# A change to a kernel

A Trainium2 kernel in raw Bass. Each change is traced through the code before it is run; then its result is given, and at the end why.

## The inputs

From the reference program:

~~~python
kernel_name = 'mk_seq_postln_d1_jaxref_r4_01a5a1'
~~~

The reference program's inputs, by name, type and shape:

~~~text
L0_attn_x: float32 [8, 512, 256]
L0_attn_Wkqv: float32 [4, 256, 768]
L0_attn_Wm1: float32 [4, 256, 512]
L0_attn_bm1: float32 [4, 512]
L0_attn_Wm2: float32 [4, 256, 256]
L0_attn_bm2: float32 [4, 256]
L0_attn_gn_g: float32 [4, 256]
L0_attn_gn_b: float32 [4, 256]
L0_attn_Wf1: float32 [4, 256, 512]
L0_attn_bf1: float32 [4, 512]
L0_attn_Wf2: float32 [4, 512, 256]
L0_attn_bf2: float32 [4, 256]
L0_attn_ln_g: float32 [4, 256]
L0_attn_ln_b: float32 [4, 256]
L0_ffn_Wr: float32 [256, 8]
L0_ffn_br: float32 [8]
L0_ffn_W1: float32 [8, 256, 1024]
L0_ffn_b1: float32 [8, 1024]
L0_ffn_W2: float32 [8, 1024, 256]
L0_ffn_b2: float32 [8, 256]
~~~

## The kernel

This version passes the check below. Parts that the changes do not touch are left out, as marked.

~~~python
from contextlib import ExitStack
import concourse.bass as bass
from concourse import mybir
F32 = mybir.dt.float32
F32R = mybir.dt.float32r
ALU = mybir.AluOpType
ACT = mybir.ActivationFunctionType
AX = mybir.AxisListType
P = 128
EPS = 1e-5
THRESH = 1e-9
DMA = 16
# ... lines 13 to 18 left out
        self.it, self.base, self.layer = it, base, layer
def network(nc, x, Wkqv, Wm1, bm1, Wm2, bm2, gn_g, gn_b, Wf1, bf1, Wf2, bf2, ln_g, ln_b,
            Wr, br, W1, b1, W2, b2, score_floor, out, h_store, folded, gate_rows, prepared):
    B, S, D = x.shape
    L = Wkqv.shape[0]
    DC = D // P
    TB = S // P
    MC = Wm1.shape[2] // P
    FC = Wf1.shape[2] // P
    SLOTS = 2
    A_, B_ = 0, 1
    PAIRS = B // SLOTS
    STEPS = L * PAIRS
    U = 4
    LC = 2 * MC + 4 * DC
    assert (DC, TB, MC, FC, U) == (2, 4, 4, 4, 4)
    LO = [0, P, 2 * P, 3 * P]
    SPANS, end = {}, 0
    for name, width in (("qk", DC * D), ("vm", DC * MC * P), ("m2", DC * D), ("f1", DC * FC * P), ("f2", FC * D)):
# ... lines 38 to 60 left out
    with ExitStack() as ctx:
        def sb(name, shape, dt=F32):
            return ctx.enter_context(nc.sbuf_tensor(name, shape, dt))
        def sem(name):
            return ctx.enter_context(nc.semaphore(name))
# ... lines 66 to 75 left out
        floor = sb("floor", [P, TB])
# ... lines 77 to 81 left out
        lc_bm1, lc_bm2, lc_gg = ([c[:, a:b] for c in lc] for a, b in ((0, 4), (4, 6), (6, 8)))
        lc_gb, lc_bf1, lc_bf2 = ([c[:, a:b] for c in lc] for a, b in ((8, 10), (10, 14), (14, 16)))
        den = slot_tiles("den", [P, 2, TB])
# ... lines 85 to 97 left out
        rstd = [sb(f"m_rstd{n}", [P, TB]) for n in range(2)]
# ... lines 99 to 104 left out
        KB = 1024
        HEAD, TAIL_A = 60 * KB + 256, 14 * KB
        RAW, FOLDED, PLAIN = 0, 16 * KB, 28 * KB
        WORK = [48 * KB + s * (HEAD + TAIL_A) for s in range(SLOTS)]
# ... lines 109 to 111 left out
        base = nc.sbuf_base
        arena = sb("arena", [P, (ENDING + 4 * KB) // 4])
        def place(name, shape, at, dt=F32):
# ... lines 115 to 128 left out
        h_in = [place(f"h_in{s}", [P, TB, D], WORK[s]) for s in range(SLOTS)]
        h_sp = [halves("h_sp", s, [P, TB, D + 2], WORK[s] + 4 * KB) for s in range(SLOTS)]
        hT_sp = [halves("hT_sp", s, [P, DC, S], WORK[s] + 12 * KB + 256) for s in range(SLOTS)]
        tu_sp = [halves("tu_sp", s, [P, DC, S], WORK[s] + 20 * KB + 256) for s in range(SLOTS)]
        ry_sp = [halves("ry_sp", s, [P, DC, S], WORK[s] + 28 * KB + 256) for s in range(SLOTS)]
        pf_sp = [halves("pf_sp", s, [P, FC, S], WORK[s] + 36 * KB + 256) for s in range(SLOTS)]
        tmp = [place(f"tmp{s}", [P, 4, S], WORK[s] + 52 * KB + 256) for s in range(SLOTS)]
        y = [place(f"y{s}", [P, DC, S], LAST[s]) for s in range(SLOTS)]
        z = [place(f"z{s}", [P, TB, D], LAST[s] + 4 * KB) for s in range(SLOTS)]
        h_out = [place(f"h_out{s}", [P, TB, D], LAST[s] + 8 * KB) for s in range(SLOTS)]
        lnv = [place(f"lnv{s}", [P, 2 * D], LAST[s] + 12 * KB) for s in range(SLOTS)]
        r_tok = [t[:, :, :].rearrange("p c (k d) -> p (c k) d", d=D) for t in y]
        xs, hs = (place(f"m_{n}s", [P, 2, TB, D], RAW + i * 8 * KB) for i, n in enumerate("xh"))
        margin = hs[:, 0, 0:2, :].rearrange("p k d -> p (k d)").rearrange("p (n a b) -> p n a b", n=NB, a=E)
        slots = [place(f"m_w{n}", [P, 2, SPLIT], at, F32R)
                 for n, at in enumerate((WORK[A_] + 8 * KB, FOLDED, PLAIN, LAST[A_]))]
        we_raw = place("we_raw", [P, RAWS, 12 * P], WORK[B_])
        acc = [place(f"m_acc{n}", [P, DC, 2 * S], at) for n, at in enumerate((WORK[A_], WORK[B_] + 50 * KB + 256))]
        t_sum = place("t_sum", [P, 4, S], WORK[A_] + 19 * KB)
        te_hi = [place(f"te_hi{n}", [P, 7, S], at, F32R) for n, at in enumerate((WORK[A_] + 27 * KB, WORK[B_] + 36 * KB + 256))]
        te_lo = [place(f"te_lo{n}", [P, 7, S], at, F32R) for n, at in enumerate((WORK[A_] + 41 * KB, LAST[B_]))]
# ... lines 150 to 154 left out
        gate_bc = [[place(f"gate_bc{n}{t}", [P, S], at) for t, at in enumerate(places)]
                   for n, places in enumerate(((ENDING, ENDING + 2 * KB), (WORK[B_] + 58 * KB + 256, LAST[A_] + 11 * KB)))]
# ... lines 157 to 164 left out
        ps = ctx.enter_context(nc.psum_tensor("ps", [P, 8, 512], F32))
        def bank(s, r):
            return ps[:, 4 * s + r, :]
        GATE, VALUE, OUT, MOMENTS = (1, 3), (2, 0), (1, 2), 3
        def score_bank(s, b):
            return bank(s, (2 + b) % 4)
# ... lines 171 to 186 left out
        s_psum, p_hi, p_lo, p_masked = sems("s_psum"), sems("p_hi"), sems("p_lo"), sems("p_masked")
        r_psum, r_kept, rT_psum = sems("r_psum"), sems("r_kept"), sems("rT_psum")
# ... lines 189 to 193 left out
        y_ready, y_hi, y_lo = sems("y_ready"), sems("y_hi"), sems("y_lo")
        f1_psum, f_ready, f_hi, f_lo = sems("f1_psum"), sems("f_ready"), sems("f_hi"), sems("f_lo")
        f2_psum, z_ready = sems("f2_psum"), sems("z_ready")
        zT_psum, z_kept, h_new = sems("zT_psum"), sems("z_kept"), sems("h_new")
        g_var, g_rstd, z_var, z_rstd = sems("g_var"), sems("g_rstd"), sems("z_var"), sems("z_rstd")
        z_normed, z_gained = sems("z_normed"), sems("z_gained")
        scale_done, gn_done, ln_done = sems("scale_done"), sems("gn_done"), sems("ln_done")
        bank_a, bank_b, bank_d, spare = (ps[:, n, :] for n in range(4))
        def out_bank(j):
            return ps[:, 4 + j, :]
# ... lines 204 to 212 left out
        up_done, s1_ready, sums, relu_ready, hid_ready, hid_used = (
            sem(n) for n in ("up_done", "s1_ready", "sums", "relu_ready", "hid_ready", "hid_used"))
# ... lines 215 to 236 left out
            a = acc[p % 2]
            return {T_B11: a[:, 0, 0:S], T_B21: a[:, 1, 0:S], T_B22: a[:, 1, S:2 * S],
                    T_1: t_sum[:, 0, :], T_2: t_sum[:, 1, :], T_3: t_sum[:, 2, :], T_4: t_sum[:, 3, :]}[m]
        def summed(q, what):
            place = ("second", "low", "third", C22, C21, C12).index(what) + 1
            if q == QUADS:
# ... lines 243 to 249 stand in the diff
                if isinstance(it, int):
                    return Step(it, it * U, layer)
                return Step(it, eng.snap(it * U), layer)
            def within(l, stop):
                with eng.Fori(1, stop) as p:
                    it = eng.snap(l * PAIRS + p)
# ... lines 256 to 267 left out
        def layernorm_out(eng, ops, s, at):
            gain, bias = (lnv[s][:, n * D:(n + 1) * D].unsqueeze(1).to_broadcast([P, TB, D]) for n in range(2))
            eng.wait_ge(lnv_loaded[s], at.layer * (2 * DMA) + 2 * DMA)
            eng.wait_ge(z_normed[s], at.base + U)
            ops.tensor_tensor(out=z[s][:, :, :], in0=z[s][:, :, :], in1=gain, op=ALU.mult).then_inc(z_gained[s], U)
            eng.wait_ge(z_gained[s], at.base + U)
            eng.wait_ge(h_stored[s], at.it * DMA + DMA)
            ops.tensor_tensor(out=h_out[s][:, :, :], in0=z[s][:, :, :], in1=bias, op=ALU.add).then_inc(h_new[s], U)
        @block.sync
        def _(sp):
            def chunks(w):
                return w.rearrange("(c p) n -> p c n", p=P)
            def load_fold_operands(l):
                if l:
                    sp.wait_ge(fold_psum, 3 * l)
                for i, dst in enumerate(raw_kqv):
                    sp.dma_start(dst.rearrange("p (c n) -> p c n", c=DC),
                                 chunks(Wkqv[l][:, i * D:(i + 1) * D])).then_inc(qkv_loaded, DMA)
# ... lines 286 to 297 left out
            def load_lnv(s, l):
                sp.dma_start(lnv[s][:, 0:D], ln_g[bass.ds(l, 1), :].to_broadcast([P, D])).then_inc(lnv_loaded[s], DMA)
                sp.dma_start(lnv[s][:, D:2 * D], ln_b[bass.ds(l, 1), :].to_broadcast([P, D])).then_inc(lnv_loaded[s], DMA)
# ... lines 301 to 369 left out
            sp.dma_start(floor[:, :], score_floor).then_inc(consts_loaded, DMA)
# ... lines 371 to 402 left out
            sp.wait_ge(r_psum[B_], DONE)
# ... lines 404 to 448 left out
        def _(pool):
# ... lines 450 to 455 left out
            for s in range(SLOTS):
                nc.gpsimd.memset(f32(h_sp[s][0][:, :, D:D + 2]), 1.0).then_inc(pool_consts, 1)
                nc.gpsimd.memset(f32(h_sp[s][1][:, :, D:D + 2]), 0.0).then_inc(pool_consts, 1)
# ... lines 459 to 461 left out
            def low_half(lo, full, hi, done, n):
                nc.gpsimd.tensor_tensor(out=lo, in0=full, in1=f32(hi), op=ALU.subtract).then_inc(done, n)
# ... lines 464 to 469 left out
            def mask_scores(s, at, blocks):
                for b in blocks:
                    pool.wait_ge(p_lo[s], at.base + b + 1)
                    hold(pool, pool_held)
                    for half in range(2):
                        part = pf_sp[s][half][:, b, LO[b]:(b + 1) * P]
# ... lines 476 to 478 left out
                    ins.then_inc(p_masked[s], 1)
            def rstd_group(s, at):
                pool.wait_ge(g_var[s], at.base + U)
                nc.gpsimd.tensor_tensor(out=gsm[s][:, 5:6], in0=gsm[s][:, 5:6], in1=neg_half[:, 0:1], op=ALU.pow).then_inc(g_rstd[s], U)
            def layernorm_rstd(s, at):
# ... lines 484 to 486 left out
                nc.gpsimd.tensor_tensor(out=zr[s][:, 1, :], in0=zr[s][:, 0, :], in1=zr[s][:, 1, :], op=ALU.mult).then_inc(z_rstd[s], 2)
# ... lines 488 to 491 left out
            def sum_weights(q):
                s = q % RAWS
                def part(n):
# ... lines 495 to 498 left out
                nc.gpsimd.tensor_tensor(out=we_raw[:, s, 8 * P:10 * P].rearrange("p (n c) -> p n c", n=2),
                                        in0=part(0).unsqueeze(1).to_broadcast([P, 2, P]),
                                        in1=we_raw[:, s, P:3 * P].rearrange("p (n c) -> p n c", n=2),
                                        op=ALU.subtract).then_inc(w_summed, 1)
                pool.wait_ge(w_summed, 3 * q + 1)
                nc.gpsimd.tensor_tensor(out=part(10), in0=part(9), in1=part(1), op=ALU.subtract).then_inc(w_summed, 1)
                pool.wait_ge(w_summed, 3 * q + 2)
                nc.gpsimd.tensor_tensor(out=part(11), in0=part(3), in1=part(10), op=ALU.add).then_inc(w_summed, 1)
            def inverse_root(n):
                pool.wait_ge(var_ready, n + 1)
                nc.gpsimd.tensor_tensor(out=rstd[n % 2][:, :], in0=rstd[n % 2][:, :], in1=neg_half[:, :], op=ALU.pow).then_inc(rstd_ready, 1)
            def low_token(p, m):
# ... lines 511 to 513 left out
                nc.gpsimd.tensor_tensor(out=te_lo[p % 2][:, m, :], in0=moving(p, m), in1=f32(te_hi[p % 2][:, m, :]),
                                        op=ALU.subtract).then_inc(t_split, 1)
            def low_hidden(q, k):
                pool.wait_ge(relu_ready, 4 * q + k + 1)
                nc.gpsimd.tensor_tensor(out=hid_lo[:, k, :], in0=full[:, k, :], in1=f32(hid_hi[:, k, :]),
                                        op=ALU.subtract).then_inc(hid_ready, 1)
# ... lines 520 to 523 left out
            def add_expert(n, j):
# ... lines 525 to 528 left out
                nc.gpsimd.tensor_tensor(out=at, in0=at, in1=out_scaled[:, j, :], op=ALU.add).then_inc(acc_added, 1)
            def body(now, before, seam, last=False):
# ... lines 531 to 558 left out
                mask_scores(B_, now, range(TB))
# ... lines 560 to 607 left out
        def _(act):
# ... lines 609 to 616 left out
            def order_constants():
                act.wait_ge(const_psum, 1)
                row = at = 0
                for c in (bm1, bm2, gn_g, gn_b, bf1, bf2):
                    n = c.shape[1] // P
                    ins = nc.scalar.activation(const_cols[:, :].rearrange("p (l c) -> p l c", l=L)[:, :, at:at + n],
                                               bank(A_, 0)[:, row:row + L * n].rearrange("p (l c) -> p l c", l=L), ACT.Copy)
# ... lines 624 to 626 left out
            def empty_fold(l):
                for i in range(3):
                    act.wait_ge(wt_psum, 3 * l + i + 1)
                    nc.scalar.activation(w_t[:, i, :], bank(B_, i), ACT.Copy).then_inc(wt_ready, 1)
                if l == 1:
                    act.wait_ge(w_lo, split_count("vm", 0))
                elif l > 1:
                    act.wait_ge(fold_stored, (l - 1) * DMA)
                for i, r in enumerate((3, 0, 1)):
                    act.wait_ge(fold_psum, 3 * l + i + 1)
                    nc.scalar.activation(raw[:, i * S:(i + 1) * S], bank(B_, r), ACT.Copy).then_inc(fold_out, 1)
# ... lines 638 to 645 left out
            def high_hT(s, at):
                for c in range(DC):
                    act.wait_ge(hT_psum[s], at.base + 2 * c + 2)
                    nc.scalar.activation(hT_sp[s][0][:, c, :], bank(s, 2 + c), ACT.Copy).then_inc(hT_hi[s], 2)
            def high_h(s, at):
                act.wait_ge(h_loaded[s], at.it * DMA + DMA)
                nc.scalar.activation(h_sp[s][0][:, :, 0:D], h_in[s][:, :, :], ACT.Copy).then_inc(h_hi[s], U)
            def high_t(s, at):
                for c in range(DC):
                    act.wait_ge(t_psum[s], at.base + 2 * c + 2)
                    nc.scalar.activation(tu_sp[s][0][:, c, :], bank(s, 2 + c), ACT.Copy).then_inc(t_hi[s], 2)
            def high_p(s, at, blocks):
                for b in blocks:
                    act.wait_ge(s_psum[s], at.base + b + 1)
# ... lines 660 to 666 stand in the diff
                    act.wait_ge(rT_psum[s], at.base + 2 * c + 2)
                    nc.scalar.activation(ry_sp[s][0][:, c, :], bank(s, 2 + c), ACT.Copy).then_inc(r_hi[s], 2)
            def gate(s, at, c):
                act.wait_ge(lc_ready[s], at.layer + 1)
                act.wait_ge(m_psum[s], at.base + 2 * c + 1)
                nc.scalar.activation(tmp[s][:, 2 + c, :], bank(s, GATE[c]), ACT.Silu,
# ... lines 673 to 676 left out
            def high_y(s, at, c):
                act.wait_ge(y_ready[s], at.base + 2 * c + 2)
                nc.scalar.activation(ry_sp[s][0][:, c, :], y[s][:, c, :], ACT.Copy).then_inc(y_hi[s], 2)
            def gelu(s, at, c):
                act.wait_ge(f1_psum[s], at.base + c + 1)
                nc.scalar.activation(tmp[s][:, c, :], bank(s, c), ACT.Gelu, bias=lc_bf1[s][:, c:c + 1]).then_inc(f_ready[s], 1)
# ... lines 683 to 685 left out
            def hidden(s, at):
                gelu(s, at, 0)
                for c in range(1, FC):
                    gelu(s, at, c)
                    high_f(s, at, c - 1)
            def keep_z(s, at):
                act.wait_ge(h_new[s], at.base + U)
                for i in range(2):
                    act.wait_ge(zT_psum[s], at.base + 2 * i + 2)
                    nc.scalar.activation(z[s][:, 2 * i:2 * i + 2, :].rearrange("p k d -> p (k d)"), bank(s, i),
                                         ACT.Copy).then_inc(z_kept[s], 2)
            def normalise_z(s, at):
                act.wait_ge(z_rstd[s], at.base + U)
                for k in range(TB):
# ... lines 700 to 711 left out
            def keep_xT(p, j):
                t, c = j // 2, j % 2
                src = spare if p else bank(A_, 2 + c)
                if p:
                    act.wait_ge(spare_full, spare_fill(p, "x", j) + 1)
                else:
                    act.wait_ge(ends_psum, j + 1)
                    act.wait_ge(r_psum[A_], DONE)
# ... lines 720 to 734 left out
            def keep_first(q):
                act.wait_ge(up_done, 7 * q + 1)
                if q:
                    act.wait_ge(sums, summed(q - 1, C21))
                nc.scalar.activation(sum1[:, :], bank_a, ACT.Copy).then_inc(s1_ready, 1)
            def relu(q, k):
# ... lines 741 to 745 left out
                else:
                    act.wait_ge(sums, summed(q, k))
# ... lines 748 to 755 left out
                elif k == C12:
# ... lines 757 to 771 left out
            def body(now, before, seam, last=False):
# ... lines 773 to 789 left out
                    keep_z(A_, before)
                else:
                    empty_fold(1)
                high_p(A_, now, range(TB))
                if not before:
                    for name in ("m2", "f1", "f2"):
                        high_weight(name, 0)
# ... lines 797 to 805 stand in the diff
                else:
                    keep_r(A_, now, range(TB))
                    empty_fold(2)
                    high_r(A_, now)
                load_table(ACT.Silu)
                for c in range(DC):
                    gate(A_, now, c)
# ... lines 813 to 818 left out
                if seam:
                    next_high_weight("f1", now.layer, f1_psum[B_], before)
# ... lines 821 to 826 left out
                high_y(A_, now, 0)
                high_p(B_, now, (1,))
                high_y(A_, now, 1)
# ... lines 830 to 833 left out
                high_f(A_, now, FC - 1)
                keep_r(B_, now, range(TB))
# ... lines 836 to 871 left out
            for c in range(DC):
                high_y(B_, LAST_STEP, c)
            high_weights(1)
            hidden(B_, LAST_STEP)
            high_f(B_, LAST_STEP, FC - 1)
# ... lines 877 to 904 left out
        def _(dve):
            def landed(ins, done, value):
                ins.then_inc(done, 1)
                dve.wait_ge(done, value)
            def sub_hi(lo, full, hi, done, n):
                nc.vector.tensor_tensor(out=lo, in0=full, in1=f32(hi), op=ALU.subtract).then_inc(done, n)
            def next_constants(s, l):
                nc.vector.tensor_copy(lc[s][:, :], const_cols[:, bass.ds(l * LC, LC)]).then_inc(lc_ready[s], 1)
            def low_hT(s, at):
                for c in range(DC):
                    dve.wait_ge(hT_hi[s], at.base + 2 * c + 2)
                    sub_hi(hT_sp[s][1][:, c, :], bank(s, 2 + c), hT_sp[s][0][:, c, :], hT_lo[s], 2)
            def low_t(s, at, c):
                dve.wait_ge(t_hi[s], at.base + 2 * c + 2)
                sub_hi(tu_sp[s][1][:, c, :], bank(s, 2 + c), tu_sp[s][0][:, c, :], t_lo[s], 2)
            def low_p(s, at, blocks):
                for b in blocks:
                    dve.wait_ge(p_hi[s], at.base + b + 1)
                    sub_hi(pf_sp[s][1][:, b, LO[b]:S], score_bank(s, b)[:, LO[b]:S], pf_sp[s][0][:, b, LO[b]:S], p_lo[s], 1)
            def low_r(s, at):
                for c in range(DC):
                    dve.wait_ge(r_hi[s], at.base + 2 * c + 2)
                    sub_hi(ry_sp[s][1][:, c, :], bank(s, 2 + c), ry_sp[s][0][:, c, :], r_lo[s], 2)
            def low_u(s, at, c):
                dve.wait_ge(u_hi[s], at.base + 2 * c + 2)
                sub_hi(tu_sp[s][1][:, c, :], tmp[s][:, c, :], tu_sp[s][0][:, c, :], u_lo[s], 2)
# ... lines 931 to 947 stand in the diff
                nc.vector.scalar_tensor_tensor(
                    out=tmp[s][:, c, :], in0=bank(s, VALUE[c]), scalar=lc_bm1[s][:, c:c + 1],
                    in1=tmp[s][:, 2 + c, :], op0=ALU.add, op1=ALU.mult).then_inc(u_ready[s], 2)
            def gated_products(s, at, meanwhile=lambda part: None):
                gated(s, at, 0)
                meanwhile(0)
                low_u(s, at, 0)
                gated(s, at, 1)
                meanwhile(1)
                low_u(s, at, 1)
            def group_parts(s):
                sq, mom, rstd = gsm[s][:, 0:2], gsm[s][:, 2:4], gsm[s][:, 5:6]
                return sq, mom, rstd, gsm[s][:, 6:8], gsm[s][:, 8:10], gsm[s][:, 10:12]
            def groupnorm_in(s, at):
                sq, mom, rstd, gain, off0, off = group_parts(s)
                base = at.it * GN_CHAIN
                for c in range(DC):
                    dve.wait_ge(m2_psum[s], at.base + 2 * c + 2)
                    ins = nc.vector.bn_stats(gstat[s][:, c, :], bank(s, OUT[c]))
                landed(ins, gn_done[s], base + 1)
# ... lines 968 to 970 left out
                landed(ins, gn_done[s], base + 2)
                landed(nc.vector.tensor_tensor(out=gin[s][:, 0:2], in0=gmv[s][:, :, 0], in1=lc_bm2[s], op=ALU.add), gn_done[s], base + 3)
                landed(nc.vector.tensor_tensor(out=sq, in0=gin[s][:, 0:2], in1=gin[s][:, 0:2], op=ALU.mult), gn_done[s], base + 4)
                nc.vector.scalar_tensor_tensor(out=gin[s][:, 2:4], in0=sq, scalar=EPS, in1=gmv[s][:, :, 1],
                                               op0=ALU.add, op1=ALU.add).then_inc(gn_in[s], U)
            def groupnorm_var(s, at):
                sq, mom, rstd, gain, off0, off = group_parts(s)
                base = at.it * GN_CHAIN
                dve.wait_ge(gn_psum[s], at.base + U)
                landed(nc.vector.tensor_reduce(out=mom, in_=bank(s, MOMENTS)[:, 0:4].rearrange("p (q c) -> p q c", c=DC),
# ... lines 981 to 1008 stand in the diff
            def residual(s, at, c):
                dve.wait_ge(f2_psum[s], at.base + 2 * c + 2)
                nc.vector.scalar_tensor_tensor(
                    out=y[s][:, c, :], in0=bank(s, c), scalar=lc_bf2[s][:, c:c + 1], in1=y[s][:, c, :],
                    op0=ALU.add, op1=ALU.add).then_inc(z_ready[s], 2)
            def layernorm_stats(s, at, blocks):
# ... lines 1015 to 1018 left out
            def layernorm_var(s, at):
                base = at.it * LN_CHAIN
                dve.wait_ge(ln_done[s], base + 2)
                hold(dve, dve_held)
                for k in range(TB):
                    ins = nc.vector.bn_aggr(zmv[s][:, k, :], zstat[s][:, k, :])
                landed(ins, ln_done[s], base + 3)
                nc.vector.tensor_scalar(zr[s][:, 1, :], zmv[s][:, :, 0], -1.0, None, ALU.mult)
                nc.vector.tensor_scalar(zr[s][:, 0, :], zmv[s][:, :, 1], EPS, None, ALU.add).then_inc(z_var[s], U)
# ... lines 1028 to 1032 left out
            def low_weights(q):
                dve.wait_ge(w_high, q + 1)
                nc.vector.tensor_tensor(out=we_lo(q), in0=we_raw[:, q % RAWS, P:12 * P], in1=f32(we_hi(q)),
                                        op=ALU.subtract).then_inc(w_split, 1)
            def block_stats(src, n):
                for k in range(TB):
                    ins = nc.vector.bn_stats(stat[n % 2][:, k, :], src(k))
                settled(ins)
            def variance(n):
                s = n % 2
                for k in range(TB):
                    ins = nc.vector.bn_aggr(mv[s][:, k, :], stat[s][:, k, :])
                settled(ins)
                nc.vector.tensor_scalar(rstd[s][:, :], mv[s][:, :, 1], EPS, None, ALU.add).then_inc(var_ready, 1)
            def normalise(dst, src, n, done, blocks=range(TB)):
                s = n % 2
                dve.wait_ge(rstd_ready, n + 1)
                for k in blocks:
                    ins = nc.vector.tensor_scalar(dst(k), src(k), mv[s][:, k, 0:1], rstd[s][:, k:k + 1], ALU.subtract, ALU.mult)
                if TB - 1 in blocks:
# ... lines 1053 to 1057 left out
            def add_retained(p, t):
                if t == 0:
                    dve.wait_ge(xh_loaded, (p + 1) * 4 * DMA)
                settled(nc.vector.tensor_tensor(out=xs[:, t, :, :], in0=xs[:, t, :, :], in1=hs[:, t, :, :], op=ALU.add))
# ... lines 1062 to 1065 left out
            def normalise_x1(p, t, blocks=range(TB)):
                normalise(token_block(t), token_block(t), x_moments(p, t), x1_ready, blocks)
            def sum_tokens(p, n):
                a = acc[p % 2]
                b11, b12, b21, b22 = a[:, 0, 0:S], a[:, 0, S:2 * S], a[:, 1, 0:S], a[:, 1, S:2 * S]
                if n == 0:
# ... lines 1072 to 1075 left out
                    settled(nc.vector.tensor_tensor(out=t_sum[:, 2, :], in0=b12, in1=b22, op=ALU.add))
                elif n == 1:
                    nc.vector.tensor_tensor(out=t_sum[:, 0, :], in0=b12, in1=b11, op=ALU.subtract).then_inc(t_summed, 1)
                elif n == 2:
                    settled(nc.vector.tensor_tensor(out=t_sum[:, 1, :], in0=b11, in1=t_sum[:, 2, :], op=ALU.subtract))
                else:
                    nc.vector.tensor_tensor(out=t_sum[:, 3, :], in0=b21, in1=t_sum[:, 1, :], op=ALU.add).then_inc(t_summed, 3)
# ... lines 1083 to 1086 left out
            def compare_scores(p, part):
                if part == 0:
                    dve.wait_ge(spare_full, spare_fill(p, "logits") + 1)
                    nc.vector.tensor_tensor(out=score[:, :, :], in0=spare[:, 0:NB * E].rearrange("p (n e) -> p n e", e=E),
                                            in1=br_bc[:, :].unsqueeze(1).to_broadcast([P, NB, E]), op=ALU.add).then_inc(spare_free, 1)
                    dve.wait_ge(spare_free, spare_fill(p, "logits") + 1)
                    settled(nc.vector.tensor_reduce(out=top, in_=score[:, :, :], op=ALU.max, axis=AX.X))
                    settled(nc.vector.tensor_tensor(out=score[:, :, :], in0=score[:, :, :], in1=each(top), op=ALU.subtract))
                else:
                    settled(nc.vector.tensor_tensor(out=margin[:, :, :, :], in0=score[:, :, :].unsqueeze(2).to_broadcast([P, NB, E, E]),
                                                   in1=score[:, :, :].unsqueeze(3).to_broadcast([P, NB, E, E]), op=ALU.subtract))
                    settled(nc.vector.scalar_tensor_tensor(out=margin[:, :, :, :], in0=margin[:, :, :, :], scalar=0.0,
                                                          in1=margin[:, :, :, :], op0=ALU.max, op1=ALU.mult))
            def find_support(p, part):
                if part == 0:
                    settled(nc.vector.tensor_reduce(out=work[:, :, :], in_=margin[:, :, :, :], op=ALU.add, axis=AX.X))
                    settled(nc.vector.tensor_scalar(work[:, :, :], work[:, :, :], LEVEL, None, ALU.is_lt))
                    settled(nc.vector.tensor_reduce(out=size, in_=work[:, :, :], op=ALU.add, axis=AX.X))
                    settled(nc.vector.reciprocal(size, size))
                elif part == 1:
                    settled(nc.vector.tensor_tensor(out=work[:, :, :], in0=work[:, :, :], in1=score[:, :, :], op=ALU.mult))
                    settled(nc.vector.tensor_reduce(out=total, in_=work[:, :, :], op=ALU.add, axis=AX.X))
                    settled(nc.vector.tensor_tensor(out=work[:, :, :], in0=work[:, :, :], in1=score[:, :, :], op=ALU.mult))
                    settled(nc.vector.tensor_reduce(out=spread, in_=work[:, :, :], op=ALU.add, axis=AX.X))
                else:
                    settled(nc.vector.tensor_tensor(out=top, in0=total, in1=size, op=ALU.mult))
                    settled(nc.vector.tensor_tensor(out=total, in0=total, in1=top, op=ALU.mult))
                    settled(nc.vector.tensor_tensor(out=spread, in0=total, in1=spread, op=ALU.subtract))
                    nc.vector.scalar_tensor_tensor(out=disc, in0=spread, scalar=LEVEL, in1=size,
                                                   op0=ALU.add, op1=ALU.mult).then_inc(disc_ready, 1)
            def close_gates(p, part):
                if part == 0:
                    dve.wait_ge(root_ready, p + 1)
                    settled(nc.vector.tensor_tensor(out=inverse, in0=inverse, in1=disc, op=ALU.mult))
                    settled(nc.vector.tensor_tensor(out=top, in0=top, in1=inverse, op=ALU.subtract))
                    settled(nc.vector.tensor_tensor(out=work[:, :, :], in0=score[:, :, :], in1=each(top), op=ALU.subtract))
                    settled(nc.vector.scalar_tensor_tensor(out=work[:, :, :], in0=work[:, :, :], scalar=0.0, in1=work[:, :, :],
                                                          op0=ALU.max, op1=ALU.mult))
                else:
                    settled(nc.vector.tensor_reduce(out=total, in_=work[:, :, :], op=ALU.add, axis=AX.X))
                    settled(nc.vector.reciprocal(size, total))
                    settled(nc.vector.tensor_tensor(out=work[:, :, :], in0=work[:, :, :], in1=each(size), op=ALU.mult))
                    if p:
                        dve.wait_ge(spare_full, spare_fill(p - 1, "gates") + 1)
                    nc.vector.scalar_tensor_tensor(out=gates[:, :, :].rearrange("p e n -> p n e"), in0=work[:, :, :], scalar=THRESH,
                                                   in1=work[:, :, :], op0=ALU.is_gt, op1=ALU.mult).then_inc(gates_ready, 1)
            def second_sum(q):
                dve.wait_ge(up_done, 7 * q + 2)
                dve.wait_ge(s1_ready, q + 1)
                if q:
                    dve.wait_ge(sums, summed(q - 1, C12))
                nc.vector.tensor_tensor(out=sum2[:, :], in0=bank_b, in1=sum1[:, :], op=ALU.add).then_inc(sums, 1)
            def third_sum(q):
                dve.wait_ge(up_done, 7 * q + 4)
                nc.vector.tensor_tensor(out=sum3[:, :], in0=bank_b, in1=sum1[:, :], op=ALU.add).then_inc(sums, 1)
            def block_sum(q, k):
# ... lines 1143 to 1145 left out
                dve.wait_ge(sums, summed(q, made))
                if q and k != C12:
                    dve.wait_ge(hid_ready, 3 * (q - 1) + k + 1)
                nc.vector.scalar_tensor_tensor(out=full[:, k, :], in0=src, scalar=b1_col(e, 2 * fp + BLOCK_ROW[k]), in1=other[:, :],
                                               op0=ALU.add, op1=ALU.add).then_inc(sums, 1)
            def low_hidden(q):
                dve.wait_ge(relu_ready, 4 * q + 4)
                nc.vector.scalar_tensor_tensor(out=hid_lo[:, C12, :], in0=full[:, C12, :], scalar=0.0, in1=f32(hid_hi[:, C12, :]),
                                               op0=ALU.max, op1=ALU.subtract).then_inc(sums, 1)
            def gate_out(n, j):
# ... lines 1156 to 1163 left out
                nc.vector.scalar_tensor_tensor(out=out_scaled[:, j, :], in0=out_bank(j), scalar=b2_col(e, j % 2),
                                               in1=gate_bc[n % 2][j // 2][:, :],
                                               op0=ALU.add, op1=ALU.mult).then_inc(out_gated, 1)
            def add_last(n, j):
# ... lines 1168 to 1170 left out
                nc.vector.tensor_tensor(out=at, in0=at, in1=out_scaled[:, j, :], op=ALU.add).then_inc(acc_added, 1)
# ... lines 1172 to 1219 left out
            def body(now, before, seam, last=False):
# ... lines 1221 to 1232 left out
                low_t(A_, now, 0)
                low_t(A_, now, 1)
                if before:
                    groupnorm_in(B_, before)
                low_p(A_, now, (0,))
                if before:
# ... lines 1239 to 1246 stand in the diff
                if seam:
                    dve.wait_ge(lc_ready[A_], now.layer + 1)
                if before:
                    gated_products(A_, now, lambda part: layernorm_stats(A_, before, HALVES[part]))
                    layernorm_var(A_, before)
                    residual(B_, before, 0)
# ... lines 1253 to 1265 left out
                groupnorm_out(A_, now)
                low_p(B_, now, range(TB))
                if before:
                    for blocks in HALVES:
                        layernorm_stats(B_, before, blocks)
                    layernorm_var(B_, before)
# ... lines 1272 to 1278 stand in the diff
                for s in range(SLOTS):
                    next_constants(s, 0)
                    dve.wait_ge(lc_ready[s], 1)
                body(now, None, False)
            def normalise_last(s, at):
                dve.wait_ge(z_rstd[s], at.base + U)
                for k in range(TB):
                    ins = nc.vector.tensor_scalar(z[s][:, k, :], z[s][:, k, :], zr[s][:, 0, k:k + 1], zr[s][:, 1, k:k + 1],
                                                  ALU.mult, ALU.add)
# ... lines 1288 to 1304 left out
            groupnorm_out(B_, LAST_STEP)
# ... lines 1306 to 1313 left out
            for part in range(2):
                compare_scores(0, part)
# ... lines 1316 to 1319 left out
            for w in range(QUADS):
# ... lines 1321 to 1343 left out
                if w == 0:
                    for part in range(3):
                        find_support(0, part)
                if w == 1:
                    for part in range(2):
                        close_gates(0, part)
# ... lines 1350 to 1363 left out
            for t in range(2):
                def block_of(k):
                    return ps[:, 2 * t + k // 2, (k % 2) * D:(k % 2 + 1) * D]
# ... lines 1367 to 1371 left out
        def _(pe):
            def mm3(out, w, x, first, last):
                nc.tensor.matmul(out, w[0], x[0], start=first, stop=False, skip_group_check=True)
                nc.tensor.matmul(out, w[0], x[1], start=False, stop=False, skip_group_check=True)
                return nc.tensor.matmul(out, w[1], x[0], start=False, stop=last, skip_group_check=True)
            def both(pair, *index):
                return [t[index] for t in pair]
            ALL = slice(None)
            def cols(n):
                return slice(n * P, (n + 1) * P)
            pe.wait_ge(pool_consts, 8)
            def fold(l):
# ... lines 1384 to 1386 left out
                for i in range(3):
                    for cc in range(DC):
                        for dh in range(DC):
                            ins = nc.tensor.transpose(bank(B_, i)[:, cc * D + dh * P:cc * D + (dh + 1) * P],
                                                      raw_kqv[i][:, dh * D + cc * P:dh * D + (cc + 1) * P], ident[:, :])
# ... lines 1392 to 1394 left out
                for dh in range(DC):
                    for cc in range(DC):
                        ins = nc.tensor.matmul(bank(B_, 3)[:, dh * D:(dh + 1) * D], wt[:, 1, cc, cols(dh)], wt[:, 0, cc, :],
# ... lines 1398 to 1400 left out
                for dh in range(DC):
                    for cc in range(DC):
                        ins = nc.tensor.matmul(bank(B_, dh), wt[:, 2, cc, cols(dh)], raw_m1[:, cc, :],
                                               start=cc == 0, stop=cc == DC - 1)
                    ins.then_inc(fold_psum, 1)
            def transpose_h(s, at):
                pe.wait_ge(h_loaded[s], at.it * DMA + DMA)
                for c in range(DC):
                    for k in range(TB):
                        ins = nc.tensor.transpose(bank(s, 2 + c)[:, cols(k)], h_in[s][:, k, cols(c)], ident[:, :])
                    ins.then_inc(hT_psum[s], 2)
            def project_t(s, at, c):
                w = weight("qk", DC)
                pe.wait_ge(w_lo, split_count("qk", at.layer))
                for k in range(DC):
                    pe.wait_ge(hT_lo[s], at.base + 2 * k + 2)
                    ins = mm3(bank(s, 2 + c), both(w, ALL, k, cols(c)), both(hT_sp[s], ALL, k), k == 0, k == DC - 1)
                ins.then_inc(t_psum[s], 2)
            def scores(s, at, blocks):
                for b in blocks:
                    q = slice(LO[b], S)
                    if b == 2:
                        pe.wait_ge(z_kept[s], at.base + U)
                    for k in range(DC):
                        pe.wait_ge(t_lo[s], at.base + 2 * k + 2)
                        ins = mm3(score_bank(s, b)[:, q], both(hT_sp[s], ALL, k, cols(b)), both(tu_sp[s], ALL, k, q),
                                  k == 0, k == DC - 1)
# ... lines 1428 to 1438 stand in the diff
                    for c in range(DC):
                        ins = nc.tensor.transpose(bank(s, 2 + c)[:, cols(k)], r_tok[s][:, k, cols(c)], ident[:, :])
                        if k == TB - 1:
                            ins.then_inc(rT_psum[s], 2)
            def gated_projection(s, at):
                w = weight("vm", DC)
                pe.wait_ge(w_lo, split_count("vm", at.layer))
                for r, n in ((GATE[0], DC), (VALUE[0], 0), (GATE[1], DC + 1), (VALUE[1], 1)):
                    for k in range(DC):
                        pe.wait_ge(r_lo[s], at.base + 2 * k + 2)
                        ins = mm3(bank(s, r), both(w, ALL, k, cols(n)), both(ry_sp[s], ALL, k), k == 0, k == DC - 1)
                    ins.then_inc(m_psum[s], 1)
            def out_projection(s, at):
                w = weight("m2", DC)
                pe.wait_ge(w_lo, split_count("m2", at.layer))
                for c in range(DC):
                    for k in range(DC):
                        pe.wait_ge(u_lo[s], at.base + 2 * k + 2)
                        ins = mm3(bank(s, OUT[c]), both(w, ALL, k, cols(c)), both(tu_sp[s], ALL, k), k == 0, k == DC - 1)
                    ins.then_inc(m2_psum[s], 2)
            def group_moments(s, at):
                pe.wait_ge(gn_in[s], at.base + U)
                nc.tensor.matmul(bank(s, MOMENTS)[:, 0:2 * DC], mean_w[:, :], gin[s][:, :], start=True,
                                 stop=True).then_inc(gn_psum[s], U)
            def up_projection(s, at, chunks=range(DC)):
# ... lines 1464 to 1474 stand in the diff
                for k in hidden:
                    pe.wait_ge(f_lo[s], at.base + k + 1)
                    ins = mm3(bank(s, c), both(w, ALL, k, cols(c)), both(pf_sp[s], ALL, k), k == 0, k == FC - 1)
                if k == FC - 1:
                    ins.then_inc(f2_psum[s], 2)
            def transpose_z(s, at):
                pe.wait_ge(z_ready[s], at.base + U)
                for k in range(TB):
                    for c in range(DC):
                        to = (k % 2) * D + c * P
                        ins = nc.tensor.transpose(bank(s, k // 2)[:, to:to + P], y[s][:, c, cols(k)], ident[:, :])
                    if k % 2:
                        ins.then_inc(zT_psum[s], 2)
            def product(q, n):
                p = q // QPP
                w, t, bank, first = ((A11, T_B11, bank_a, True), (S2, T_2, bank_b, True), (S1, T_1, bank_d, True),
# ... lines 1491 to 1503 left out
                if n == 1 and q:
                    pe.wait_ge(sums, summed(q - 1, C21))
                if n == 2 and q:
                    pe.wait_ge(sums, summed(q - 1, C12))
                if n == 3:
                    pe.wait_ge(sums, summed(q, "second"))
                if n == 4:
                    pe.wait_ge(s1_ready, q + 1)
                if n == 5:
                    pe.wait_ge(sums, summed(q, "third"))
                if n == 6:
                    pe.wait_ge(sums, summed(q, C22))
                if q % QPP == 0:
                    pe.wait_ge(t_split, 7 * p + t + 1)
                mm3(bank, [h(q)[:, cols(w)] for h in (we_hi, we_lo)], [h[p % 2][:, t, :] for h in (te_hi, te_lo)],
                    first, True).then_inc(up_done, 1)
            def down(q, k, dh):
# ... lines 1521 to 1524 left out
                if dh == 0 and k == C12:
                    pe.wait_ge(sums, summed(q + 1, "low"))
                elif dh == 0:
# ... lines 1528 to 1534 left out
                ins = mm3(out_bank(j), [h(q)[:, cols(at)] for h in (we_hi, we_lo)], [h[:, k, :] for h in (hid_hi, hid_lo)],
# ... lines 1536 to 1538 left out
                elif fp == FP - 1 and not opens:
                    ins.then_inc(out_psum, 1)
            def transpose_x1(p, j):
                t, c = j // 2, j % 2
                dst = spare if p else bank(A_, 2 + c)
# ... lines 1544 to 1546 left out
                elif t:
                    pe.wait_ge(xT_kept, c + 1)
                for k in range(TB):
                    ins = nc.tensor.transpose(dst[:, cols(k)], xs[:, t, k, cols(c)], ident[:, :])
                ins.then_inc(spare_full if p else ends_psum, 1)
            def route(p, quarter):
# ... lines 1553 to 1557 left out
                for n in range(quarter * NB // 4, (quarter + 1) * NB // 4):
                    for c in range(DC):
                        ins = nc.tensor.matmul(spare[:, n * E:(n + 1) * E], acc[p % 2][:, c, cols(n)], wr[:, c, :],
# ... lines 1561 to 1567 left out
            def transpose_out(p, j):
# ... lines 1569 to 1571 left out
                dst = ps[:, j, :] if last else spare
                if not last:
                    pe.wait_ge(spare_free, spare_fill(p + 1, "z", j))
                for k in range(2):
                    for c in range(DC):
                        ins = nc.tensor.transpose(dst[:, k * D + c * P:k * D + (c + 1) * P],
# ... lines 1578 to 1581 left out
                elif j % 2:
                    ins.then_inc(ends_psum, 1)
            def body(now, before, seam, last=False):
                transpose_h(A_, now)
                if before:
                    gated_projection(B_, before)
                for c in range(DC):
                    project_t(A_, now, c)
                if before:
                    transpose_z(A_, before)
# ... lines 1592 to 1601 stand in the diff
                else:
                    fold(2)
                transpose_r(A_, now)
                if before:
                    up_projection(B_, before, (1,))
                gated_projection(A_, now)
                if before:
# ... lines 1609 to 1623 left out
                scores(B_, now, range(TB))
# ... lines 1625 to 1632 left out
            def first(now):
                fold(0)
                pe.wait_ge(consts_loaded, 7 * DMA)
                nc.tensor.transpose(bank(A_, 0)[:, 0:L * LC], const_rows[:, :], ident[0:L * LC, 0:L * LC]).then_inc(const_psum, 1)
# ... lines 1637 to 1694 left out
def build(nc, x, Wkqv, Wm1, bm1, Wm2, bm2, gn_g, gn_b, Wf1, bf1, Wf2, bf2, ln_g, ln_b,
          Wr, br, W1, b1, W2, b2, score_floor, out):
    B, S, D = x.shape
    L = Wkqv.shape[0]
    pairs = B // 2
    h_store = nc.dram_tensor("h_store", ((L + 1) * pairs, 2, S, D), F32, kind="Internal").ap()
    folded = nc.dram_tensor("folded", (L, P, 6 * D), F32, kind="Internal").ap()
# ... lines 1702 to 1709 left out
def kernel(**inputs):
# ... lines 1711 to 1714 left out
    B, S, D = arrays["in_L0_attn_x"].shape
    row = np.float32(np.sqrt(D)) * (1 + np.sqrt(np.arange(S, dtype=np.float32)))
# ... lines 1717 to 1723 left out
~~~

## The check

Each version is built for the chip and then run in the instruction-level simulator with its race detector on. The run must end, and the outputs must be finite and agree with the reference within bounds. A version can fail by a data race, a semaphore race, a deadlock, NaN or inf, wrong values, a read of memory that it has not written, or a refusal by the build. The simulator fills memory that was never written with NaN and refuses most reads of bytes that still belong to an earlier tile.

## Change 1, to the kernel above

~~~diff
--- before.py
+++ after.py
@@ -243,7 +243,7 @@
                 return 6 * q
             return 6 * q - 1 + place if q else place - (place > 2)
         EARLY, LATE = 0, 1
-        SCALE_CHAIN, GN_CHAIN, LN_CHAIN = 9, 10, 3
+        SCALE_CHAIN, GN_CHAIN, LN_CHAIN = 6, 10, 3
         block = ctx.enter_context(nc.Block())
         def run_steps(eng, first, body):
             def at(it, layer):
@@ -660,7 +660,7 @@
                     nc.scalar.activation(pf_sp[s][0][:, b, LO[b]:S], score_bank(s, b)[:, LO[b]:S], ACT.Copy).then_inc(p_hi[s], 1)
             def keep_r(s, at, blocks):
                 for k in blocks:
-                    act.wait_ge(scale_done[s], at.it * SCALE_CHAIN + (3 if k < 2 else 3 * k))
+                    act.wait_ge(scale_done[s], at.it * SCALE_CHAIN + (3 if k < 2 else 6))
                     nc.scalar.activation(r_tok[s][:, k, :], score_bank(s, k)[:, 0:D], ACT.Copy, scale=den[s][:, 1, k:k + 1]).then_inc(r_kept[s], 1)
             def high_r(s, at):
                 for c in range(DC):
@@ -797,9 +797,9 @@
                 if seam:
                     next_high_weight("m2", now.layer, m2_psum[B_], before)
                 if before:
-                    for c in range(DC):
-                        high_y(B_, before, c)
+                    high_y(B_, before, 0)
                     keep_r(A_, now, range(TB))
+                    high_y(B_, before, 1)
                     high_r(A_, now)
                     hidden(B_, before)
                     high_f(B_, before, FC - 1)
@@ -931,17 +931,16 @@
             def low_y(s, at, c):
                 dve.wait_ge(y_hi[s], at.base + 2 * c + 2)
                 sub_hi(ry_sp[s][1][:, c, :], y[s][:, c, :], ry_sp[s][0][:, c, :], y_lo[s], 2)
-            def divide(s, at):
-                base = at.it * SCALE_CHAIN
-                for n, (k, width) in enumerate(((0, 2), (2, 1), (3, 1))):
-                    r = (2 + k) % 4
-                    sums = ps[:, 4 * s + r:4 * s + r + width, D]
-                    dve.wait_ge(r_psum[s], at.base + k + width)
-                    landed(nc.vector.tensor_tensor(out=den[s][:, 0, k:k + width], in0=sums, in1=floor[:, k:k + width], op=ALU.max),
-                           scale_done[s], base + 3 * n + 1)
-                    landed(nc.vector.scalar_tensor_tensor(out=den[s][:, 0, k:k + width], in0=sums, scalar=-1.0, in1=den[s][:, 0, k:k + width],
-                                                          op0=ALU.mult, op1=ALU.max), scale_done[s], base + 3 * n + 2)
-                    nc.vector.reciprocal(den[s][:, 1, k:k + width], den[s][:, 0, k:k + width]).then_inc(scale_done[s], 1)
+            def divide(s, at, half):
+                base, k = at.it * SCALE_CHAIN + 3 * half, 2 * half
+                r = (2 + k) % 4
+                sums = ps[:, 4 * s + r:4 * s + r + 2, D]
+                dve.wait_ge(r_psum[s], at.base + k + 2)
+                landed(nc.vector.tensor_tensor(out=den[s][:, 0, k:k + 2], in0=sums, in1=floor[:, k:k + 2], op=ALU.max),
+                       scale_done[s], base + 1)
+                landed(nc.vector.scalar_tensor_tensor(out=den[s][:, 0, k:k + 2], in0=sums, scalar=-1.0, in1=den[s][:, 0, k:k + 2],
+                                                      op0=ALU.mult, op1=ALU.max), scale_done[s], base + 2)
+                nc.vector.reciprocal(den[s][:, 1, k:k + 2], den[s][:, 0, k:k + 2]).then_inc(scale_done[s], 1)
             def gated(s, at, c):
                 dve.wait_ge(m_psum[s], at.base + 2 * c + 2)
                 dve.wait_ge(gate_ready[s], at.base + 2 * c + 2)
@@ -981,28 +980,29 @@
                                                op=ALU.add, axis=AX.X), gn_done[s], base + 5)
                 nc.vector.scalar_tensor_tensor(out=rstd, in0=mom[:, 0:1], scalar=mom[:, 0:1], in1=mom[:, 1:2],
                                                op0=ALU.mult, op1=ALU.subtract, reverse1=True).then_inc(g_var[s], U)
-            def groupnorm_out(s, at):
+            def groupnorm_out(s, at, meanwhile=lambda part: None):
                 sq, mom, rstd, gain, off0, off = group_parts(s)
                 base = at.it * GN_CHAIN
-                dve.wait_ge(g_rstd[s], at.base + U)
-                landed(nc.vector.tensor_scalar(gain, lc_gg[s], rstd, None, ALU.mult), gn_done[s], base + 6)
                 def gained(c):
                     nc.vector.scalar_tensor_tensor(
                         out=tmp[s][:, c, :], in0=bank(s, OUT[c]), scalar=gain[:, c:c + 1], in1=f32(hT_sp[s][0][:, c, :]),
                         op0=ALU.mult, op1=ALU.add).then_inc(gn_done[s], 1)
-                nc.vector.scalar_tensor_tensor(out=off0, in0=lc_bm2[s], scalar=mom[:, 0:1], in1=gain,
-                                               op0=ALU.subtract, op1=ALU.mult).then_inc(gn_done[s], 1)
                 def summed(c):
                     nc.vector.scalar_tensor_tensor(
                         out=y[s][:, c, :], in0=tmp[s][:, c, :], scalar=off[:, c:c + 1], in1=f32(hT_sp[s][1][:, c, :]),
                         op0=ALU.add, op1=ALU.add).then_inc(y_ready[s], 2)
+                dve.wait_ge(g_rstd[s], at.base + U)
+                landed(nc.vector.tensor_scalar(gain, lc_gg[s], rstd, None, ALU.mult), gn_done[s], base + 6)
+                landed(nc.vector.scalar_tensor_tensor(out=off0, in0=lc_bm2[s], scalar=mom[:, 0:1], in1=gain,
+                                                      op0=ALU.subtract, op1=ALU.mult), gn_done[s], base + 7)
+                nc.vector.tensor_tensor(out=off, in0=off0, in1=lc_gb[s], op=ALU.add).then_inc(gn_done[s], 1)
                 gained(0)
-                dve.wait_ge(gn_done[s], base + 7)
-                nc.vector.tensor_tensor(out=off, in0=off0, in1=lc_gb[s], op=ALU.add).then_inc(gn_done[s], 1)
                 dve.wait_ge(gn_done[s], base + 9)
                 summed(0)
                 gained(1)
+                meanwhile(0)
                 low_y(s, at, 0)
+                meanwhile(1)
                 dve.wait_ge(gn_done[s], base + 10)
                 summed(1)
                 low_y(s, at, 1)
@@ -1239,8 +1239,10 @@
                     groupnorm_var(B_, before)
                 low_p(A_, now, (1, 2, 3))
                 if before:
-                    groupnorm_out(B_, before)
-                divide(A_, now)
+                    groupnorm_out(B_, before, lambda half: divide(A_, now, half))
+                else:
+                    for half in range(2):
+                        divide(A_, now, half)
                 low_r(A_, now)
                 if last:
                     sum_moments(0, 1)
@@ -1272,7 +1274,8 @@
                 if last:
                     for t in range(2):
                         normalise_x1(0, t)
-                divide(B_, now)
+                for half in range(2):
+                    divide(B_, now, half)
                 low_r(B_, now)
             def first(now):
                 dve.wait_ge(const_ready, 1)
@@ -1428,11 +1431,15 @@
                     ins.then_inc(s_psum[s], 1)
             def retain(s, at):
                 pe.wait_ge(h_lo[s], at.base + U)
-                for k in range(TB):
-                    pe.wait_ge(p_masked[s], at.base + k + 1)
-                    for b in range(k + 1):
+                for b in range(TB):
+                    for k in range(b, TB):
+                        if k == b:
+                            pe.wait_ge(p_masked[s], at.base + b + 1)
+                        elif b == 0:
+                            pe.wait_ge(p_lo[s], at.base + k + 1)
                         ins = mm3(score_bank(s, k)[:, 0:D + 2], both(pf_sp[s], ALL, b, cols(k)), both(h_sp[s], ALL, b), b == 0, b == k)
-                    ins.then_inc(r_psum[s], 1)
+                        if k == b:
+                            ins.then_inc(r_psum[s], 1)
             def transpose_r(s, at):
                 for k in range(TB):
                     pe.wait_ge(r_kept[s], at.base + max(k + 1, DC))
@@ -1464,11 +1471,20 @@
                 w = weight("f1", DC)
                 pe.wait_ge(w_lo, split_count("f1", at.layer))
                 for k in chunks:
-                    pe.wait_ge(y_lo[s], at.base + 2 * k + 2)
-                    for n in range(FC):
-                        ins = mm3(bank(s, n), both(w, ALL, k, cols(n)), both(ry_sp[s], ALL, k), k == 0, k == DC - 1)
-                        if k == DC - 1:
-                            ins.then_inc(f1_psum[s], 1)
+                    w_of = [both(w, ALL, k, cols(n)) for n in range(FC)]
+                    x_hi, x_lo = both(ry_sp[s], ALL, k)
+                    if k == 0:
+                        pe.wait_ge(y_hi[s], at.base + 2)
+                        for n in range(FC):
+                            for part in range(2):
+                                nc.tensor.matmul(bank(s, n), w_of[n][part], x_hi, start=part == 0, stop=False, skip_group_check=True)
+                        pe.wait_ge(y_lo[s], at.base + 2)
+                        for n in range(FC):
+                            nc.tensor.matmul(bank(s, n), w_of[n][0], x_lo, start=False, stop=False, skip_group_check=True)
+                    else:
+                        pe.wait_ge(y_lo[s], at.base + 2 * k + 2)
+                        for n in range(FC):
+                            mm3(bank(s, n), w_of[n], (x_hi, x_lo), False, True).then_inc(f1_psum[s], 1)
             def down_projection(s, at, c, hidden=range(FC)):
                 w = weight("f2", FC)
                 pe.wait_ge(w_lo, split_count("f2", at.layer))
@@ -1592,10 +1608,10 @@
                     out_projection(B_, before)
                 else:
                     fold(1)
-                scores(A_, now, (0, 1, 2))
+                scores(A_, now, (0, 1))
                 if before:
                     group_moments(B_, before)
-                scores(A_, now, (3,))
+                scores(A_, now, (2, 3))
                 retain(A_, now)
                 if before:
                     up_projection(B_, before, (0,))
~~~

### Trace

1. The hunks, in diff order.
- `SCALE_CHAIN` goes from 9 to 6: `scale_done` values per step.
- `keep_r`: for k of 2 and 3 the wait becomes +6, where it was +6 and +9.
- Scalar `body`: `keep_r(A_)` moves between `high_y(B_, before, 0)` and `high_y(B_, before, 1)`.
- `divide` becomes a half of two blocks: `den`, `floor`, column D of two banks, `r_psum`, `scale_done`.
- `groupnorm_out`: `off` is computed before `gained(0)`, `off0` is now landed, and `meanwhile` runs on both sides of `low_y(0)`; `gn_done`, `y_ready`.
- Vector `body`: `divide(A_)` runs inside `groupnorm_out(B_)`; the first step and `divide(B_)` loop over halves.
- `retain`: b becomes the outer loop, with waits on `p_masked` and `p_lo`; banks `score_bank(s, k)`, `r_psum`.
- `up_projection`: chunk 0 starts on `y_hi` with the high moving half, and takes the low half after `y_lo`; banks 0 to 3 of slot s.
- PE `body`: `group_moments(B_)` moves ahead of `scores(A_, b=2)`.

2. The counts of `divide`. Half 0 has base it*6: the two landed ops reach +1 and +2, the reciprocal +3. Half 1 has base it*6+3 and reaches +4, +5, +6. Step 1 therefore starts at 6 and ends at 12. `keep_r` at it=1 waits 9 for k=0,1 and 12 for k=2,3. Every step has exactly two halves, both in the first `body` and in `divide(B_)`. All increments come from the Vector engine in program order. The counts close.

3. The views of `divide`. Half 0: r=2, banks 2 and 3, which are blocks 0 and 1, after `r_psum` base+2. Half 1: r=(2+2)%4=0, banks 0 and 1, blocks 2 and 3, after base+4. `ps[:, 4*s+r:4*s+r+2, D]` is [P,2], matching `den[s][:, 0, k:k+2]` and `floor[:, k:k+2]`. Each landed op has one PSUM input and an SBUF second input. The reciprocal reads `den` after `landed` at base+2. Legal.

4. `retain`, by hand. With b=0: k=0 waits `p_masked` 1, and k=1,2,3 wait `p_lo` 2,3,4. With b=1: k=1 waits `p_masked` 2; k=2,3 run on. The last trip is b=3, k=3, after `p_masked` 4. Could a matmul overwrite scores still being read? Bank k is read by `high_p` and then by `low_p`; `p_lo` k+1 follows both reads of block k. For k=0, `p_masked` 1 follows `p_lo` 1. Closed.

5. Does b=0, k=1 read an unmasked operand? It reads `pf_sp[:, 0, cols(1)]`, while `mask_scores` for b=0 touches only `LO[0]:P`. For b=1, `cols(1)` is the masked block, and its wait is there at k==b. Do the interleaved groups clear each other's bits? The Trainium skill's PSUM page confines the clear to one bank × the written quadrants, and the four k have four different banks. Each has `start` at b==0. Closed.

6. `r_psum` is raised when b==k, after the last product into bank k, so values 1 to 4 still mean blocks 0 to 3. After `r_psum` 2 the PE writes only banks 0 and 1 of the slot, while Vector half 0 and `keep_r` k=0,1 read banks 2 and 3. Half 1 reads 0 and 1 only after 4. `transpose_r` waits `r_kept` 2 for its first writes to banks 2 and 3. No bank meets two engines here.

7. Can the new interleaving hang? Vector: `summed(0)` raises `y_ready[B_]`, `gained(1)`, then half 0 waits `r_psum[A_]` 2. PE `retain(A_)` needs `p_lo[A_]` and `p_masked[A_]`; `low_p(A_, (1,2,3))` precedes `groupnorm_out`. The Pool order is left out, but masks need `p_lo` and `rstd_group` needs `g_var`, and both are produced earlier on the Vector engine. `low_y(0)` then needs `y_hi` 2, which Scalar gives before `keep_r(A_)`. Scalar `keep_r` needs `scale_done` +6 from `meanwhile(1)`, then `high_y(B_, 1)` needs `summed(1)`, issued after that. PE chunk 0 needs `y_hi` and `y_lo` base+2, both reachable. No cycle.

8. The moved `group_moments`. It waits `gn_in[B_]`, from `groupnorm_in(B_)`, which needs `m2_psum[B_]` from the earlier `out_projection`. `scores(A_, b=2)` keeps its `z_kept` wait. `high_p(A_)` for block 0 needs only scores 0. Closed.

9. `gn_done` counts in `groupnorm_out`: gain +6, off0 +7, off +8, `gained(0)` +9, `gained(1)` +10. `off` is computed after the landed +7; `summed(0)` waits +9, which covers `off` and `gained(0)`; `summed(1)` waits +10. Closed.

10. `up_projection`, chunk 0. The arithmetic is complete: for each n, high weight × high, low weight × high, and later high weight × low; the first has start=True. Chunk 1 adds with `mm3(..., False, True)`. The banks are `bank(s, n)`, n=0..3. The former wait was `y_lo` base+2; the first eight matmuls now wait only `y_hi` base+2. What else did the removed wait guard?

11. Readers of these banks: `gained(c)` reads `bank(s, OUT[c])` with `OUT = (1, 2)`, so `gained(0)` reads bank 1 and `gained(1)` bank 2. The Vector order is `summed(0)`, `gained(1)`, `meanwhile(0)`, `low_y(s, at, 0)`. Previously `y_lo` +2 came from `low_y(0)`, behind `gained(1)` on the same queue, so the PE could not touch bank 2 earlier. Bank 1 remains covered: `summed(0)` waits `gn_done` +9.

12. Is `gained(1)` ordered before the new start matmul into bank 2? The chain is `summed(0)` raises `y_ready` +2, `high_y` waits `y_ready` at base+2 and raises `y_hi` +2, and the PE proceeds. `gained(1)` is issued after `summed(0)`, so it is not in this chain. Its own increment, `gn_done` +10, is awaited only by the Vector engine.

13. Could an earlier PE instruction supply the order? `up_projection(B_, before, (0,))` follows `retain(A_)`, whose waits are `h_lo`, `p_masked` and `p_lo` of A_. The printed `p_lo` work precedes `groupnorm_out(B_)`; none of it requires `gained(1)`. The `w_lo` wait concerns weights. `r_psum` flows from PE to Vector, the opposite direction. So the matmul at n=2, with start=True, overwrites `ps[:, 6, :]` while `gained(1)` may still be reading it. The Trainium skill's PSUM page says a TensorE write and a VectorE read in one bank × quadrant collide and the hardware does not arbitrate. In time, `high_y` and four matmuls on banks 0 and 1 usually give `gained(1)` a head start, but no semaphore says so.

14. Remaining places. Bank 3 (`MOMENTS`) is read in `groupnorm_var`, before `summed(0)`; bank 0 was last read by `gated(1)`, earlier still. The same hazard applies wherever `up_projection` follows `groupnorm_out`, slot A_ included unless left-out lines add a wait.

15. Weighing: the `divide` counts, the `retain` order and the moved calls close. One access does not: the chunk 0 matmul into bank 2 of slot B_ is ordered after `summed(0)` only, and not after `gained(1)`, which reads that bank. It arises at the first step with a `before`, whatever the values. The forecast is a data race on PSUM; a pass would need a detector that looks only at overlap in simulated time.

Verdict before the run: it fails with a data race (chance of passing: 17 in 100).

### Result

The version failed with a data race.

~~~text
PsumBankConflict: PSUM bank conflict (core 0): PE WRITE(ps) and the earlier DVE READ(ps) both use PSUM bank 2, partitions 0-31, and nothing orders them: the earlier instruction is DVE instruction #41 and engine PE is only synchronized with DVE instructions through #40.
Prior Instruction I-7264 : DVE TensorScalarPtr out=[dt.float32@tmp0_76_set+512:[[2048, 128], [1, 512]]] in=[dt.float32@ps_set+1024:[[4096, 128], [1, 512]], dt.float32@gsm0_set+7:[[12, 128], [1, 1]], dt.float32@hT_sp00_60_set+512:[[1024, 128], [1, 512]]] op0=AluOpType.mult reverse0=False op1=AluOpType.add reverse1=False apply_transpose=False is_tensor_scalar_addr=False is_scalar_tensor_tensor=True is_tensor_tensor_scan=False negate_second_output=False  update:S[gn_done0]++1
Current Instruction I-12763 :  PE Matmult out=[dt.float32@ps_set+1024:[[4096, 128], [1, 512]]] in=[dt.float32r@ry_sp00_68_set:[[1024, 128], [1, 512]], dt.float32r@w_plain0_52_set+768:[[2560, 128], [1, 128]]] start_tensor_calc=True stop_tensor_calc=False tile_size=(128, 128) tile_position=(0, 0) 
~~~

## Trying a fix

Steps 12 and 13 found this fault; the message shows it in slot A_, step 14's case. DVE #41 is `gained(1)`, reading bank 2; the PE, synchronized through #40, issues the n=2 start matmul. Moving `gained(1)` ahead of `summed(0)` makes `y_ready`, hence `y_hi`, cover that read.

~~~diff
--- before.py
+++ after.py
@@ -999,6 +999,6 @@
                 gained(0)
                 dve.wait_ge(gn_done[s], base + 9)
+                gained(1)
                 summed(0)
-                gained(1)
                 meanwhile(0)
                 low_y(s, at, 0)
~~~

Both PSUM reads of `groupnorm_out` now precede the first `y_ready` increment on the Vector queue, so the PE's `y_hi` wait covers banks 1 and 2 in either slot. The counts stay: `gained(1)` still makes +10, after the wait for +9, and `summed(1)` still waits +10. No wait is added and neither call moves past one, so no cycle arises. The remaining risk is a fault in later steps, which the first run did not reach. Chance of passing: 88 in 100.

The patched version passed the check.

The run confirms that exchanging the two calls is enough for the check; the patched version was not run on a chip. It cures the fault, and in both slots, since one `groupnorm_out` serves them. It gives up an overlap: `summed(0)`, and so the matmuls on banks 0 and 1, now come behind `gained(1)`. The early start on `y_hi` stays. No other printed place needs mending.

## Why change 1 failed

The deciding rule comes from the Trainium skill's PSUM page: two engines on one PSUM bank × quadrant must be ordered, since a TensorE write and a VectorE read there at the same time raise an error and mostly spoil the read. So the result on a chip can be wrong whenever the two overlap. Before the change, the wait on `y_lo` guarded bank 2 as well as the operand.

The trace in hindsight. Steps 11 to 13 decided it, and they hold.

Step 15 is false in "One access does not": it counts the pair in slot B_ alone, which does need a `before`, whereas the reported pair is in slot A_. `groupnorm_out(A_, now)` stands outside `if before`, so the read in slot A_ needs no `before`; the call of `up_projection` for A_ is in left-out lines, and the message shows its matmul. Step 14 had included A_, subject to left-out lines, and the result settles that doubt. The B_ pair is the same fault by the printed lines and has no separate run; the patched version orders it too.

The counts for `divide`, `retain` and `gn_done` recount correctly. The patched version keeps them, with `gained(1)` still making `gn_done` +10.

To carry over. When a matmul is moved ahead of a wait to start on an earlier operand, list every access to its output banks by another engine that the old wait also covered, and check that each is still ordered before the matmul, by the new wait or by another.
